# A change to a kernel

A Trainium2 kernel in raw Bass. Each change is traced through the code before it is run; then its result is given, and at the end why.

## The reference

~~~python
import numpy as np
import jax
import jax.numpy as jnp
def _softmax(x, axis=-1):
    return jax.nn.softmax(x, axis=axis)
def _gelu(x):
    return jax.nn.gelu(x, approximate=True)
def _silu(x):
    return jax.nn.silu(x)
def _sigmoid(x):
    return jax.nn.sigmoid(x)
def _layernorm(x, axis=-1, eps=1e-05):
    m = jnp.mean(x, axis=axis, keepdims=True)
    v = jnp.var(x, axis=axis, keepdims=True)
    return (x - m) / jnp.sqrt(v + eps)
def _scatter_add(tgt, idx, src, axis=0):
    return tgt.at[idx].add(src)
def _segment_sum(src, seg, n):
    return jax.ops.segment_sum(src, seg, n)
kernel_name = 'mk_adj_resnorm_d1_adj_r2_ab6410'
def setup_inputs(seed: int=0):
    np.random.seed(seed)
    _w = jnp.asarray
    def _rec_inputs():
        import jax
        import jax.numpy as jnp
        _gk = jax.random.key(seed)
        x = 7.22e-05 + 1 * jax.random.normal(jax.random.fold_in(_gk, 1), (8, 2048, 128), jnp.float32)
        _a = jax.random.bernoulli(jax.random.fold_in(_gk, 2), 0.0078125, (2048, 2048))
        _a = jnp.logical_or(_a, jnp.swapaxes(_a, -1, -2))
        _a = jnp.logical_or(_a, jnp.eye(2048, dtype=bool))
        _af = _a.astype(jnp.float32)
        _af = _af * jax.random.uniform(jax.random.fold_in(_gk, 3), (2048, 2048), jnp.float32, 0.05, 0.119748)
        adj = _af
        return (x, adj)
    x, adj = _rec_inputs()
    def _L0_gnn_setup():
        import jax, jax.numpy as jnp
        import numpy as np
        B, N, F_IN, F_OUT = (8, 2048, 128, 128)
        key = jax.random.key(seed)
        k1, k2, k3 = jax.random.split(key, 3)
        H = jax.random.normal(k1, (B, N, F_IN), dtype=jnp.float32)
        W = jax.random.normal(k2, (F_IN, F_OUT), dtype=jnp.float32) * (1.0 / np.sqrt(F_IN))
        A = jax.random.normal(k3, (N, N), dtype=jnp.float32) * (1.414 * np.sqrt(2.0 / (N + N)))
        return {'H': H, 'W': W, 'A': A}
    _L0_gnn_all = _L0_gnn_setup()
    _L0_gnn_in = {k: v for k, v in _L0_gnn_all.items() if k in ('W',)}
    del _L0_gnn_all
    return {'x': x, 'adj': adj, 'L0_gnn_W': _L0_gnn_in['W']}
def reference(x, adj, L0_gnn_W):
    import jax
    import jax.numpy as jnp
    def _L0_gnn_ref(H, W, A):
        import jax, jax.numpy as jnp
        import numpy as np
        B, N, F_IN, F_OUT = (8, 2048, 128, 128)
        HW = jnp.einsum('bnf,fo->bno', H, W)
        A_norm = jax.nn.relu((A + A.T) * 0.5)
        D = jnp.sum(A_norm, axis=1)
        D_safe = jnp.where(D > 0, D, 1.0)
        d_inv_sqrt = jnp.where(D > 0, D_safe ** (-0.5), 0.0)
        DAD = d_inv_sqrt[:, None] * A_norm * d_inv_sqrt[None, :]
        L_norm = jnp.eye(N, dtype=H.dtype) - DAD
        out = jnp.einsum('nm,bmo->bno', L_norm, HW)
        return jax.nn.relu(out)
    x = _layernorm(x + _L0_gnn_ref(x, L0_gnn_W, adj), axis=-1)
    return x
_drawn_inputs = setup_inputs
def setup_inputs(seed=0):
    import zlib
    import numpy as np
    out = dict(_drawn_inputs(seed))
    spreads = {}
    factors = {}
    for name, (base, spread) in spreads.items():
        noise = np.random.default_rng([zlib.crc32(name.encode()), seed]).standard_normal(out[name].shape)
        drawn = base * np.exp(spread * noise) if base else spread * noise
        out[name] = jnp.asarray(drawn.astype(out[name].dtype))
    for name, factor in factors.items():
        out[name] = (out[name] * factor).astype(out[name].dtype)
    return out
~~~

## The kernel

This version passes the check below.

~~~python
from contextlib import ExitStack
import concourse.bass as bass
from concourse import mybir
B, N, F = 8, 2048, 128
P = 128
TILES = N // P
HALF_B = B // 2
HALF = HALF_B * F
HALVES = 2 * TILES
EPS = 1e-5
L_SCALE = 2.0 ** 15
HW_TOP = 2.0 ** 13
QUARTER = TILES // 4
SPLIT_EARLY = 16
def triangle():
    return [(i, j0, min(4, i + 1 - j0)) for i in range(TILES) for j0 in range(0, i + 1, 4)]
def gcn_layernorm(nc, x, adj, w, out):
    f32, f16, i32 = mybir.dt.float32, mybir.dt.float16, mybir.dt.int32
    ALU, ACT, AX = mybir.AluOpType, mybir.ActivationFunctionType, mybir.AxisListType
    x_tiles = x.rearrange("b (t p) f -> t p b f", p=P)
    out_tiles = out.rearrange("b (t p) f -> t p b f", p=P)
    adj_tiles = adj.rearrange("(t p) n -> t p n", p=P)
    GROUPS = triangle()
    MIRRORED = [k for k, (i, j0, nb) in enumerate(GROUPS) if j0 < i]
    ctx = ExitStack()
    with ctx:
        def sb(name, shape, dt):
            return ctx.enter_context(nc.sbuf_tensor(name, shape, dt))
        def sem(name):
            return ctx.enter_context(nc.semaphore(name))
        S = sb("S", [P, TILES, N], f32)
        H = sb("H", [P, HALVES + 2, HALF], f32)
        Hs = H[:, :, :].bitcast(f16)
        Lh = sb("Lh", [P, TILES, P], f16)
        Ll = sb("Ll", [P, TILES, P], f16)
        ident = sb("ident", [P, P], f32)
        ones = sb("ones", [P, P], f32)
        w_sb = sb("w_sb", [P, F], f32)
        diag = sb("diag", [P, 4, P], f32)
        peak = sb("peak", [P, HALVES], f32)
        peak1 = sb("peak1", [P, 1], f32)
        peakrow = sb("peakrow", [1, P], f32)
        peakall = sb("peakall", [1, 1], f32)
        power = sb("power", [P, 1], f32)
        inverse = sb("inverse", [P, 1], f32)
        hw_scale = sb("hw_scale", [P, 1], f32)
        unscale = sb("unscale", [P, 1], f32)
        rowpart = sb("rowpart", [P, TILES, 4], f32)
        dlow = sb("dlow", [P, TILES], f32)
        dhigh = sb("dhigh", [P, TILES], f32)
        deg = sb("deg", [P, TILES], f32)
        degs = sb("degs", [P, TILES], f32)
        droot = sb("droot", [P, TILES], f32)
        dinv = sb("dinv", [P, TILES], f32)
        dtmp = sb("dtmp", [P, TILES], f32)
        dneg = sb("dneg", [P, TILES], f32)
        conv = sb("conv", [P, B * F], f32)
        stats = sb("stats", [P, B, 6], f32)
        mv = sb("mv", [P, B, 2], f32)
        var = sb("var", [P, B], f32)
        std = sb("std", [P, B], f32)
        rstd = sb("rstd", [P, B], f32)
        ntmp = sb("ntmp", [P, B], f32)
        epsc = sb("epsc", [P, 1], f32)
        bank = [ctx.enter_context(nc.psum_tensor(f"bank{n}", [P, HALF], f32)) for n in range(8)]
        turned = bank[0:4]
        second = bank[4:6]
        colsum = bank[6][:, 0:TILES * TILES].rearrange("p (j i) -> p j i", i=TILES)
        misc = bank[7]
        product = bank[0:4]
        drow = bank[4:8]
        def x_stage(t):
            return S[:, 7 + t // 2, (t % 2) * B * F:(t % 2 + 1) * B * F].rearrange("p (b f) -> p b f", b=B)
        def xT_stage(k):
            return S[:, TILES - 1, (k % 4) * HALF:(k % 4 + 1) * HALF]
        def columns(t):
            return S[:, :, bass.ds(t * P, P)]
        w_loaded = sem("w_loaded")
        x_loaded = [sem(f"x_loaded{t}") for t in range(TILES)]
        adj_loaded = [sem(f"adj_loaded{i}") for i in range(TILES)]
        consts = sem("consts")
        x_turned = sem("x_turned")
        xT_copied = sem("xT_copied")
        hw_done = sem("hw_done")
        hw_kept = sem("hw_kept")
        peak_kept = sem("peak_kept")
        peak_step = sem("peak_step")
        peak_turned = sem("peak_turned")
        peak_spread = sem("peak_spread")
        scale_ready = sem("scale_ready")
        hw_high = sem("hw_high")
        hw_low = sem("hw_low")
        adj_turned = sem("adj_turned")
        sums_done = sem("sums_done")
        relu_done = sem("relu_done")
        s_turned = sem("s_turned")
        mirrored_dve = sem("mirrored_dve")
        mirrored_act = sem("mirrored_act")
        deg_step = sem("deg_step")
        deg_ready = sem("deg_ready")
        root_done = sem("root_done")
        diag_ready = sem("diag_ready")
        drow_ready = sem("drow_ready")
        l_step = sem("l_step")
        l_ready = sem("l_ready")
        l_high = sem("l_high")
        l_low = sem("l_low")
        quarter_used = sem("quarter_used")
        conv_used = sem("conv_used")
        relu_out = sem("relu_out")
        res_loaded = [sem("res_loaded_even"), sem("res_loaded_odd")]
        n_step = sem("n_step")
        var_ready = sem("var_ready")
        std_ready = sem("std_ready")
        out_ready = sem("out_ready")
        stored = sem("stored")
        def early(k):
            return MIRRORED.index(k) % 3 != 2
        def copied_before(k, by_dve):
            return sum(early(m) == by_dve for m in MIRRORED if m < k)
        block = ctx.enter_context(nc.Block())
        @block.sync
        def _(sp):
            sp.dma_start(x_stage(0), x_tiles[0]).then_inc(x_loaded[0], 16)
            sp.dma_start(w_sb[:, :], w).then_inc(w_loaded, 16)
            for t in range(1, TILES):
                sp.dma_start(x_stage(t), x_tiles[t]).then_inc(x_loaded[t], 16)
            for i in range(TILES):
                if i == TILES - 1:
                    sp.wait_ge(hw_done, HALVES)
                elif i >= 7:
                    sp.wait_ge(x_turned, 4 * (i - 6))
                sp.dma_start(S[:, i, :], adj_tiles[i]).then_inc(adj_loaded[i], 16)
            def residual(t, parity):
                sp.wait_ge(l_high, 4 * t + 4)
                sp.wait_ge(l_low, 4 * t + 4)
                sp.dma_start(columns(t)[:, 0:B, :], x_tiles[bass.ds(t, 1)].rearrange("t p b f -> (t p) b f"))\
                  .then_inc(res_loaded[parity], 16)
            def store(t):
                sp.wait_ge(out_ready, t + 1)
                sp.dma_start(out_tiles[bass.ds(t, 1)].rearrange("t p b f -> (t p) b f"), columns(t)[:, B:2 * B, :])\
                  .then_inc(stored, 16)
            residual(0, 0)
            residual(1, 1)
            store(0)
            with sp.Fori(1, TILES - 2, 2) as t:
                residual(t + 1, 0)
                store(t)
                residual(t + 2, 1)
                store(t + 1)
            store(TILES - 1)
            sp.wait_ge(stored, 16 * TILES)
        @block.gpsimd
        def _(pool):
            nc.gpsimd.memset(ident[:, :], 0.0).then_inc(consts, 1)
            nc.gpsimd.memset(ones[:, :], 1.0).then_inc(consts, 1)
            nc.gpsimd.memset(rowpart[:, :, :], 0.0).then_inc(consts, 1)
            nc.gpsimd.memset(epsc[:, :], EPS).then_inc(consts, 1)
            pool.wait_ge(consts, 4)
            nc.gpsimd.affine_select(out=ident[:, :], in_=ident[:, :], compare_op=ALU.not_equal, fill=1.0,
                                    base=0, pattern=[[-1, P]], channel_multiplier=1).then_inc(consts, 1)
        @block.tensor
        def _(pe):
            pe.wait_ge(consts, 5)
            pe.wait_ge(w_loaded, 16)
            def turn_x(k):
                t, half = divmod(k, 2)
                pe.wait_ge(x_loaded[t], 16)
                if k >= 4:
                    pe.wait_ge(xT_copied, k - 3)
                for b in range(HALF_B):
                    last = nc.tensor.transpose(turned[k % 4][:, b * P:(b + 1) * P],
                                               x_stage(t)[:, half * HALF_B + b, :], ident[:, :])
                last.then_inc(x_turned, 1)
            def times_w(k):
                pe.wait_ge(xT_copied, k + 1)
                if k >= 2:
                    pe.wait_ge(peak_kept, k - 1)
                for b in range(HALF_B):
                    last = nc.tensor.matmul(second[k % 2][:, b * F:(b + 1) * F], xT_stage(k)[:, b * P:(b + 1) * P],
                                            w_sb[:, :], start=True, stop=True)
                last.then_inc(hw_done, 1)
            for k in range(HALVES + 2):
                if k < HALVES:
                    turn_x(k)
                if k >= 2:
                    times_w(k - 2)
            pe.wait_ge(peak_step, 1)
            nc.tensor.transpose(misc[0:1, 0:P], peak1[:, :], ident[:, :]).then_inc(peak_turned, 1)
            pe.wait_ge(peak_step, 2)
            nc.tensor.matmul(misc[:, P:P + 1], ones[0:1, :], peakall[:, :], start=True, stop=True)\
              .then_inc(peak_spread, 1)
            def turn_adj(k):
                i, j0, nb = GROUPS[k]
                pe.wait_ge(adj_loaded[j0 + nb - 1], 16)
                if k >= 4:
                    pe.wait_ge(sums_done, k - 3)
                else:
                    pe.wait_ge(xT_copied, HALVES - 3 + k)
                for n in range(nb):
                    last = nc.tensor.transpose(turned[k % 4][:, n * P:(n + 1) * P],
                                               S[:, j0 + n, i * P:(i + 1) * P], ident[:, :])
                last.then_inc(adj_turned, 1)
            def turn_s(k):
                m = MIRRORED.index(k)
                i, j0, nb = GROUPS[k]
                pe.wait_ge(relu_done, k + 1)
                if m >= 2:
                    b4 = MIRRORED[m - 2]
                    pe.wait_ge(mirrored_dve if early(b4) else mirrored_act, copied_before(b4, early(b4)) + 1)
                else:
                    pe.wait_ge(peak_kept, HALVES)
                for n in range(min(nb, i - j0)):
                    block_ij = S[:, i, (j0 + n) * P:(j0 + n + 1) * P]
                    nc.tensor.transpose(second[m % 2][:, n * P:(n + 1) * P], block_ij, ident[:, :])
                    last = nc.tensor.matmul(colsum[:, j0 + n, i:i + 1], block_ij, ones[:, 0:1],
                                            start=True, stop=True)
                last.then_inc(s_turned, 1)
            pe.wait_ge(peak_step, 3)
            for k in range(len(GROUPS) + 2):
                if k < len(GROUPS):
                    turn_adj(k)
                if k - 2 in MIRRORED:
                    turn_s(k - 2)
            def spread_d(q):
                pe.wait_ge(diag_ready, q + 1)
                nc.tensor.matmul(drow[q][:, :], ones[:, :], diag[:, :, :].rearrange("p t n -> p (t n)"),
                                 start=True, stop=True).then_inc(drow_ready, 1)
            for q in range(4):
                spread_d(q)
            def quarter(t, parity, q, first):
                pe.wait_ge(l_low, 4 * t + q + 1)
                if first:
                    pe.wait_ge(hw_low, 2 * QUARTER * (q + 1))
                for m in range(q * QUARTER, (q + 1) * QUARTER):
                    for left, part in ((Lh, 0), (Lh, 1), (Ll, 0)):
                        for half in range(2):
                            right = Hs[:, 2 * m + half, part * HALF:(part + 1) * HALF]
                            last = nc.tensor.matmul(product[2 * parity + half][:, :], left[:, m, :], right,
                                                    start=(m == 0 and left is Lh and part == 0),
                                                    stop=(m == TILES - 1 and left is Ll))
                last.then_inc(quarter_used, 1)
            def tile(t, parity, first=False, reuse=True):
                if reuse:
                    pe.wait_ge(relu_out, 2 * t - 2)
                for q in range(4):
                    quarter(t, parity, q, first)
            tile(0, 0, first=True, reuse=False)
            tile(1, 1, reuse=False)
            with pe.Fori(2, TILES - 1, 2) as t:
                tile(t, 0)
                tile(t + 1, 1)
        @block.scalar
        def _(act):
            for k in range(HALVES):
                act.wait_ge(x_turned, k + 1)
                if k >= 4:
                    act.wait_ge(hw_done, k - 3)
                nc.scalar.activation(xT_stage(k), turned[k % 4][:, :], ACT.Copy).then_inc(xT_copied, 1)
            def high(k):
                if k >= 2:
                    act.wait_ge(hw_low, k - 1)
                nc.scalar.activation(Hs[:, k, 0:HALF], H[:, k + 2, :], ACT.Copy, scale=hw_scale[:, :])\
                  .then_inc(hw_high, 1)
            def relu(k):
                i, j0, nb = GROUPS[k]
                area = S[:, i, j0 * P:(j0 + nb) * P]
                act.wait_ge(sums_done, k + 1)
                nc.scalar.activation(area, area, ACT.Relu, scale=0.5, accum_out=rowpart[:, i, j0 // 4:j0 // 4 + 1])\
                  .then_inc(relu_done, 1)
            def mirror(k):
                i, j0, nb = GROUPS[k]
                m, nb = MIRRORED.index(k), min(nb, i - j0)
                act.wait_ge(s_turned, m + 1)
                nc.scalar.activation(S[:, j0:j0 + nb, i * P:(i + 1) * P],
                                     second[m % 2][:, 0:nb * P].rearrange("p (t n) -> p t n", n=P), ACT.Copy)\
                  .then_inc(mirrored_act, 1)
            act.wait_ge(consts, 5)
            split = 0
            for k in range(len(GROUPS) + 3):
                if k < len(GROUPS):
                    relu(k)
                if k - 3 in MIRRORED and not early(k - 3):
                    mirror(k - 3)
                if k == 3:
                    act.wait_ge(scale_ready, 1)
                if k >= 3 and k % 2 and split < SPLIT_EARLY:
                    high(split)
                    split += 1
            act.wait_ge(deg_ready, 1)
            nc.scalar.activation(droot[:, :], degs[:, :], ACT.Sqrt).then_inc(root_done, 1)
            def l_highs(t, first=False):
                act.wait_ge(l_ready, t + 1)
                for q in range(4):
                    if not first:
                        act.wait_ge(quarter_used, 4 * t + q - 3)
                    nc.scalar.activation(Lh[:, q * QUARTER:(q + 1) * QUARTER, :],
                                         columns(t)[:, q * QUARTER:(q + 1) * QUARTER, :], ACT.Copy)\
                      .then_inc(l_high, 1)
            def norm(t, parity, reuse=True):
                if reuse:
                    act.wait_ge(conv_used, t)
                act.wait_ge(peak_step, 7)
                act.wait_ge(quarter_used, 4 * t + 4)
                for half in range(2):
                    nc.scalar.activation(conv[:, half * HALF:(half + 1) * HALF], product[2 * parity + half][:, :],
                                         ACT.Relu, scale=unscale[:, :]).then_inc(relu_out, 1)
                act.wait_ge(var_ready, t + 1)
                nc.scalar.activation(std[:, :], var[:, :], ACT.Sqrt).then_inc(std_ready, 1)
            l_highs(0, first=True)
            for k in range(split, HALVES):
                high(k)
            l_highs(1)
            norm(0, 0, reuse=False)
            with act.Fori(1, TILES - 2, 2) as t:
                l_highs(t + 1)
                norm(t, 1)
                l_highs(t + 2)
                norm(t + 1, 0)
            norm(TILES - 1, 1)
        @block.vector
        def _(dve):
            for k in range(HALVES):
                dve.wait_ge(hw_done, k + 1)
                nc.vector.tensor_copy(H[:, k + 2, :], second[k % 2][:, :]).then_inc(hw_kept, 1)
                nc.vector.tensor_reduce(peak[:, k:k + 1], second[k % 2][:, :], AX.X, ALU.max,
                                        apply_absolute_value=True).then_inc(peak_kept, 1)
            dve.wait_ge(peak_kept, HALVES)
            nc.vector.tensor_reduce(peak1[:, :], peak[:, :], AX.X, ALU.max).then_inc(peak_step, 1)
            dve.wait_ge(peak_turned, 1)
            nc.vector.tensor_reduce(peakall[:, :], misc[0:1, 0:P], AX.X, ALU.max).then_inc(peak_step, 1)
            nc.vector.memset(bank[6][:, :], 0.0).then_inc(peak_step, 1)
            dve.wait_ge(peak_spread, 1)
            nc.vector.tensor_scalar(power[:, :], misc[:, P:P + 1], 2.0 ** -100, 2.0 ** 126, ALU.max, ALU.min)\
              .then_inc(peak_step, 1)
            dve.wait_ge(peak_step, 4)
            nc.vector.tensor_scalar(power[:, :].bitcast(i32), power[:, :].bitcast(i32), 0x7F800000, None,
                                    ALU.bitwise_and).then_inc(peak_step, 1)
            dve.wait_ge(peak_step, 5)
            nc.vector.tensor_scalar(inverse[:, :].bitcast(i32), power[:, :].bitcast(i32), -1.0,
                                    float(254 << 23), ALU.mult, ALU.add).then_inc(peak_step, 1)
            nc.vector.tensor_scalar(unscale[:, :], power[:, :], 1.0 / (HW_TOP * L_SCALE), None, ALU.mult)\
              .then_inc(peak_step, 1)
            dve.wait_ge(peak_step, 7)
            nc.vector.tensor_scalar(hw_scale[:, :], inverse[:, :], HW_TOP, None, ALU.mult).then_inc(scale_ready, 1)
            def low(k):
                dve.wait_ge(hw_high, k + 1)
                nc.vector.scalar_tensor_tensor(out=Hs[:, k, HALF:2 * HALF], in0=H[:, k + 2, :],
                                               scalar=hw_scale[:, :], in1=Hs[:, k, 0:HALF],
                                               op0=ALU.mult, op1=ALU.subtract).then_inc(hw_low, 1)
            def add(k):
                i, j0, nb = GROUPS[k]
                area = S[:, i, j0 * P:(j0 + nb) * P]
                dve.wait_ge(adj_loaded[i], 16)
                dve.wait_ge(adj_turned, k + 1)
                nc.vector.tensor_tensor(area, area, turned[k % 4][:, 0:nb * P], ALU.add).then_inc(sums_done, 1)
            def mirror(k):
                i, j0, nb = GROUPS[k]
                m, nb = MIRRORED.index(k), min(nb, i - j0)
                dve.wait_ge(s_turned, m + 1)
                nc.vector.tensor_copy(S[:, j0:j0 + nb, i * P:(i + 1) * P],
                                      second[m % 2][:, 0:nb * P].rearrange("p (t n) -> p t n", n=P))\
                  .then_inc(mirrored_dve, 1)
            split = 0
            dve.wait_ge(scale_ready, 1)
            for k in range(len(GROUPS) + 3):
                if k < len(GROUPS):
                    add(k)
                if k - 3 in MIRRORED and early(k - 3):
                    mirror(k - 3)
                if k >= 3 and k % 2 and split < SPLIT_EARLY:
                    low(split)
                    split += 1
            dve.wait_ge(relu_done, len(GROUPS))
            nc.vector.tensor_reduce(dlow[:, :], rowpart[:, :, :], AX.X, ALU.add).then_inc(deg_step, 1)
            dve.wait_ge(s_turned, len(MIRRORED))
            nc.vector.tensor_reduce(dhigh[:, :], colsum, AX.X, ALU.add).then_inc(deg_step, 1)
            dve.wait_ge(deg_step, 2)
            nc.vector.tensor_tensor(deg[:, :], dlow[:, :], dhigh[:, :], ALU.add).then_inc(deg_step, 1)
            dve.wait_ge(deg_step, 3)
            nc.vector.scalar_tensor_tensor(out=degs[:, :], in0=deg[:, :], scalar=0.0, in1=deg[:, :],
                                           op0=ALU.is_le, op1=ALU.add).then_inc(deg_ready, 1)
            dve.wait_ge(root_done, 1)
            nc.vector.reciprocal(dinv[:, :], droot[:, :]).then_inc(deg_step, 1)
            dve.wait_ge(deg_step, 4)
            nc.vector.tensor_tensor(dtmp[:, :], dinv[:, :], dinv[:, :], ALU.mult).then_inc(deg_step, 1)
            dve.wait_ge(deg_step, 5)
            nc.vector.tensor_tensor(dtmp[:, :], dtmp[:, :], degs[:, :], ALU.mult).then_inc(deg_step, 1)
            dve.wait_ge(deg_step, 6)
            nc.vector.tensor_scalar(dtmp[:, :], dtmp[:, :], -0.5, 1.5, ALU.mult, ALU.add).then_inc(deg_step, 1)
            dve.wait_ge(deg_step, 7)
            nc.vector.tensor_tensor(dinv[:, :], dinv[:, :], dtmp[:, :], ALU.mult).then_inc(deg_step, 1)
            dve.wait_ge(deg_step, 8)
            nc.vector.scalar_tensor_tensor(out=dinv[:, :], in0=deg[:, :], scalar=0.0, in1=dinv[:, :],
                                           op0=ALU.is_gt, op1=ALU.mult).then_inc(deg_step, 1)
            dve.wait_ge(deg_step, 9)
            nc.vector.tensor_scalar(dneg[:, :], dinv[:, :], -L_SCALE, None, ALU.mult).then_inc(deg_step, 1)
            dve.wait_ge(deg_step, 10)
            for q in range(4):
                if q:
                    dve.wait_ge(drow_ready, q)
                nc.vector.tensor_tensor(diag[:, :, :], ident[:, :].unsqueeze(1).to_broadcast([P, 4, P]),
                                        dneg[:, 4 * q:4 * q + 4].unsqueeze(2).to_broadcast([P, 4, P]), ALU.mult)\
                  .then_inc(diag_ready, 1)
            dve.wait_ge(drow_ready, 4)
            def l_tile(t, q, r):
                cols = columns(t)
                nc.vector.tensor_tensor(cols, cols, dinv[:, :].unsqueeze(2).to_broadcast([P, TILES, P]), ALU.mult)\
                  .then_inc(l_step, 1)
                dve.wait_ge(l_step, t * 2 + 1)
                nc.vector.tensor_tensor(cols, cols,
                                        drow[q][:, r * P:(r + 1) * P].unsqueeze(1).to_broadcast([P, TILES, P]),
                                        ALU.mult).then_inc(l_step, 1)
                dve.wait_ge(l_step, t * 2 + 2)
                dblock = S[:, bass.ds(t, 1), bass.ds(t * P, P)].rearrange("p o n -> p (o n)")
                nc.vector.scalar_tensor_tensor(out=dblock, in0=ident[:, :], scalar=L_SCALE, in1=dblock,
                                               op0=ALU.mult, op1=ALU.add).then_inc(l_ready, 1)
            def l_lows(t):
                for q in range(4):
                    dve.wait_ge(l_high, 4 * t + q + 1)
                    part = slice(q * QUARTER, (q + 1) * QUARTER)
                    nc.vector.tensor_tensor(Ll[:, part, :], columns(t)[:, part, :], Lh[:, part, :], ALU.subtract)\
                      .then_inc(l_low, 1)
            N_STEPS = 7
            def norm(t):
                cols = columns(t)
                n0 = t * N_STEPS
                dve.wait_ge(relu_out, 2 * t + 2)
                dve.wait_ge(res_loaded[t % 2], 16 * (t // 2 + 1))
                nc.vector.tensor_tensor(cols[:, B:2 * B, :], conv[:, :].rearrange("p (b f) -> p b f", f=F),
                                        cols[:, 0:B, :], ALU.add).then_inc(conv_used, 1)
                dve.wait_ge(conv_used, t + 1)
                for b in range(B):
                    last = nc.vector.bn_stats(stats[:, b, :], cols[:, B + b, :])
                last.then_inc(n_step, 1)
                dve.wait_ge(n_step, n0 + 1)
                for b in range(B):
                    last = nc.vector.bn_aggr(mv[:, b, :], stats[:, b, :])
                last.then_inc(n_step, 1)
                dve.wait_ge(n_step, n0 + 2)
                nc.vector.tensor_scalar(var[:, :], mv[:, :, 1], EPS, None, ALU.add).then_inc(var_ready, 1)
                dve.wait_ge(std_ready, t + 1)
                nc.vector.reciprocal(rstd[:, :], std[:, :]).then_inc(n_step, 1)
                dve.wait_ge(n_step, n0 + 3)
                nc.vector.tensor_tensor(ntmp[:, :], rstd[:, :], rstd[:, :], ALU.mult).then_inc(n_step, 1)
                dve.wait_ge(n_step, n0 + 4)
                nc.vector.tensor_tensor(ntmp[:, :], ntmp[:, :], var[:, :], ALU.mult).then_inc(n_step, 1)
                dve.wait_ge(n_step, n0 + 5)
                nc.vector.tensor_scalar(ntmp[:, :], ntmp[:, :], -0.5, 1.5, ALU.mult, ALU.add).then_inc(n_step, 1)
                dve.wait_ge(n_step, n0 + 6)
                nc.vector.tensor_tensor(rstd[:, :], rstd[:, :], ntmp[:, :], ALU.mult).then_inc(n_step, 1)
                dve.wait_ge(n_step, n0 + 7)
                for b in range(B):
                    last = nc.vector.tensor_scalar(cols[:, B + b, :], cols[:, B + b, :], mv[:, b, 0:1],
                                                   rstd[:, b:b + 1], ALU.subtract, ALU.mult)
                last.then_inc(out_ready, 1)
            l_tile(0, 0, 0)
            l_lows(0)
            for k in range(split, HALVES):
                low(k)
            for r in range(1, 4):
                l_tile(r, 0, r)
                l_lows(r)
                norm(r - 1)
            for q in range(1, 4):
                for r in range(4):
                    l_tile(4 * q + r, q, r)
                    l_lows(4 * q + r)
                    norm(4 * q + r - 1)
            norm(TILES - 1)
def kernel(x, adj, L0_gnn_W):
    import numpy as np
    import concourse.bacc as bacc
    from concourse.bass_utils import run_bass_kernel_spmd
    nc = bacc.Bacc("TRN2", target_bir_lowering=False, num_devices=1, dynamic_dma_scratch_size=1024)
    arrays, args = {}, []
    for name, a in (("x", x), ("adj", adj), ("L0_gnn_W", L0_gnn_W)):
        a = np.ascontiguousarray(a)
        arrays[f"in_{name}"] = a
        args.append(nc.dram_tensor(f"in_{name}", a.shape, mybir.dt.from_np(a.dtype), kind="ExternalInput").ap())
    args.append(nc.dram_tensor("out", (B, N, F), mybir.dt.float32, kind="ExternalOutput").ap())
    gcn_layernorm(nc, *args)
    return run_bass_kernel_spmd(nc, [arrays], core_ids=[0]).results[0]["out"]
~~~

## The check

Each version is built for the chip and then run in the instruction-level simulator with its race detector on. The run must end, and the outputs must be finite and agree with the reference within bounds. A version can fail by a data race, a semaphore race, a deadlock, NaN or inf, wrong values, a read of memory that it has not written, or a refusal by the build. The simulator fills memory that was never written with NaN and refuses most reads of bytes that still belong to an earlier tile.

## Change 1, to the kernel above

~~~diff
--- before.py
+++ after.py
@@ -10,7 +10,9 @@
 EPS = 1e-5
 L_SCALE = 2.0 ** 15
 HW_TOP = 2.0 ** 13
+LAG = 2
 QUARTER = TILES // 4
+SECOND = 3
 SPLIT_EARLY = 16
 def triangle():
     return [(i, j0, min(4, i + 1 - j0)) for i in range(TILES) for j0 in range(0, i + 1, 4)]
@@ -31,8 +33,10 @@
         S = sb("S", [P, TILES, N], f32)
         H = sb("H", [P, HALVES + 2, HALF], f32)
         Hs = H[:, :, :].bitcast(f16)
-        Lh = sb("Lh", [P, TILES, P], f16)
-        Ll = sb("Ll", [P, TILES, P], f16)
+        L16 = sb("L16", [P, 2, TILES, P], f16)
+        Lh, Ll = L16[:, 0], L16[:, 1]
+        above = L16[:, :, :, :].rearrange("p a t n -> p (a t n)").bitcast(f32)\
+                               .rearrange("p (t n) -> p t n", n=P)
         ident = sb("ident", [P, P], f32)
         ones = sb("ones", [P, P], f32)
         w_sb = sb("w_sb", [P, F], f32)
@@ -62,11 +66,12 @@
         rstd = sb("rstd", [P, B], f32)
         ntmp = sb("ntmp", [P, B], f32)
         epsc = sb("epsc", [P, 1], f32)
+        warm = sb("warm", [P, 1], f32)
         bank = [ctx.enter_context(nc.psum_tensor(f"bank{n}", [P, HALF], f32)) for n in range(8)]
         turned = bank[0:4]
-        second = bank[4:6]
-        colsum = bank[6][:, 0:TILES * TILES].rearrange("p (j i) -> p j i", i=TILES)
+        second = bank[4:4 + SECOND]
         misc = bank[7]
+        lastsum = misc[:, 2 * P:2 * P + TILES]
         product = bank[0:4]
         drow = bank[4:8]
         def x_stage(t):
@@ -94,8 +99,10 @@
         sums_done = sem("sums_done")
         relu_done = sem("relu_done")
         s_turned = sem("s_turned")
+        last_summed = sem("last_summed")
         mirrored_dve = sem("mirrored_dve")
         mirrored_act = sem("mirrored_act")
+        above_summed = sem("above_summed")
         deg_step = sem("deg_step")
         deg_ready = sem("deg_ready")
         root_done = sem("root_done")
@@ -116,8 +123,9 @@
         stored = sem("stored")
         def early(k):
             return MIRRORED.index(k) % 3 != 2
-        def copied_before(k, by_dve):
-            return sum(early(m) == by_dve for m in MIRRORED if m < k)
+        def wait_mirrored(engine, k):
+            before = sum(early(m) == early(k) for m in MIRRORED if m < k)
+            engine.wait_ge(mirrored_dve if early(k) else mirrored_act, before + 1)
         block = ctx.enter_context(nc.Block())
         @block.sync
         def _(sp):
@@ -159,6 +167,14 @@
             pool.wait_ge(consts, 4)
             nc.gpsimd.affine_select(out=ident[:, :], in_=ident[:, :], compare_op=ALU.not_equal, fill=1.0,
                                     base=0, pattern=[[-1, P]], channel_multiplier=1).then_inc(consts, 1)
+            nc.gpsimd.memset(above, 0.0).then_inc(above_summed, 1)
+            for m, k in enumerate(MIRRORED[:-4]):
+                i, j0, nb = GROUPS[k]
+                area = above[:, j0:j0 + min(nb, i - j0), :]
+                wait_mirrored(pool, k)
+                pool.wait_ge(above_summed, m + 1)
+                nc.gpsimd.tensor_tensor(area, area, S[:, j0:j0 + min(nb, i - j0), i * P:(i + 1) * P], ALU.add)\
+                  .then_inc(above_summed, 1)
         @block.tensor
         def _(pe):
             pe.wait_ge(consts, 5)
@@ -174,10 +190,10 @@
                 last.then_inc(x_turned, 1)
             def times_w(k):
                 pe.wait_ge(xT_copied, k + 1)
-                if k >= 2:
-                    pe.wait_ge(peak_kept, k - 1)
+                if k >= SECOND:
+                    pe.wait_ge(hw_kept, k - SECOND + 1)
                 for b in range(HALF_B):
-                    last = nc.tensor.matmul(second[k % 2][:, b * F:(b + 1) * F], xT_stage(k)[:, b * P:(b + 1) * P],
+                    last = nc.tensor.matmul(second[k % SECOND][:, b * F:(b + 1) * F], xT_stage(k)[:, b * P:(b + 1) * P],
                                             w_sb[:, :], start=True, stop=True)
                 last.then_inc(hw_done, 1)
             for k in range(HALVES + 2):
@@ -205,23 +221,28 @@
                 m = MIRRORED.index(k)
                 i, j0, nb = GROUPS[k]
                 pe.wait_ge(relu_done, k + 1)
-                if m >= 2:
-                    b4 = MIRRORED[m - 2]
-                    pe.wait_ge(mirrored_dve if early(b4) else mirrored_act, copied_before(b4, early(b4)) + 1)
+                if m >= SECOND:
+                    wait_mirrored(pe, MIRRORED[m - SECOND])
                 else:
-                    pe.wait_ge(peak_kept, HALVES)
+                    pe.wait_ge(hw_kept, HALVES)
                 for n in range(min(nb, i - j0)):
                     block_ij = S[:, i, (j0 + n) * P:(j0 + n + 1) * P]
-                    nc.tensor.transpose(second[m % 2][:, n * P:(n + 1) * P], block_ij, ident[:, :])
-                    last = nc.tensor.matmul(colsum[:, j0 + n, i:i + 1], block_ij, ones[:, 0:1],
-                                            start=True, stop=True)
-                last.then_inc(s_turned, 1)
-            pe.wait_ge(peak_step, 3)
-            for k in range(len(GROUPS) + 2):
+                    last = nc.tensor.transpose(second[m % SECOND][:, n * P:(n + 1) * P], block_ij, ident[:, :])
+                if i == TILES - 1:
+                    last.then_inc(s_turned, 1)
+                    for n in range(min(nb, i - j0)):
+                        block_ij = S[:, i, (j0 + n) * P:(j0 + n + 1) * P]
+                        last = nc.tensor.matmul(lastsum[:, j0 + n:j0 + n + 1], block_ij, ones[:, 0:1],
+                                                start=True, stop=True)
+                    last.then_inc(last_summed, 1)
+                else:
+                    last.then_inc(s_turned, 1)
+            pe.wait_ge(peak_step, 4)
+            for k in range(len(GROUPS) + LAG):
                 if k < len(GROUPS):
                     turn_adj(k)
-                if k - 2 in MIRRORED:
-                    turn_s(k - 2)
+                if k - LAG in MIRRORED:
+                    turn_s(k - LAG)
             def spread_d(q):
                 pe.wait_ge(diag_ready, q + 1)
                 nc.tensor.matmul(drow[q][:, :], ones[:, :], diag[:, :, :].rearrange("p t n -> p (t n)"),
@@ -252,11 +273,20 @@
                 tile(t + 1, 1)
         @block.scalar
         def _(act):
+            act.wait_ge(consts, 5)
+            nc.scalar.activation(warm[:, :], epsc[:, :], ACT.Sqrt)
+            def keep_hw(k):
+                act.wait_ge(hw_done, k + 1)
+                nc.scalar.activation(H[:, k + 2, :], second[k % SECOND][:, :], ACT.Copy).then_inc(hw_kept, 1)
             for k in range(HALVES):
                 act.wait_ge(x_turned, k + 1)
                 if k >= 4:
                     act.wait_ge(hw_done, k - 3)
                 nc.scalar.activation(xT_stage(k), turned[k % 4][:, :], ACT.Copy).then_inc(xT_copied, 1)
+                if k >= 2:
+                    keep_hw(k - 2)
+            keep_hw(HALVES - 2)
+            keep_hw(HALVES - 1)
             def high(k):
                 if k >= 2:
                     act.wait_ge(hw_low, k - 1)
@@ -273,15 +303,14 @@
                 m, nb = MIRRORED.index(k), min(nb, i - j0)
                 act.wait_ge(s_turned, m + 1)
                 nc.scalar.activation(S[:, j0:j0 + nb, i * P:(i + 1) * P],
-                                     second[m % 2][:, 0:nb * P].rearrange("p (t n) -> p t n", n=P), ACT.Copy)\
+                                     second[m % SECOND][:, 0:nb * P].rearrange("p (t n) -> p t n", n=P), ACT.Copy)\
                   .then_inc(mirrored_act, 1)
-            act.wait_ge(consts, 5)
             split = 0
-            for k in range(len(GROUPS) + 3):
+            for k in range(len(GROUPS) + LAG + 1):
+                if k - LAG - 1 in MIRRORED and not early(k - LAG - 1):
+                    mirror(k - LAG - 1)
                 if k < len(GROUPS):
                     relu(k)
-                if k - 3 in MIRRORED and not early(k - 3):
-                    mirror(k - 3)
                 if k == 3:
                     act.wait_ge(scale_ready, 1)
                 if k >= 3 and k % 2 and split < SPLIT_EARLY:
@@ -321,15 +350,14 @@
         @block.vector
         def _(dve):
             for k in range(HALVES):
-                dve.wait_ge(hw_done, k + 1)
-                nc.vector.tensor_copy(H[:, k + 2, :], second[k % 2][:, :]).then_inc(hw_kept, 1)
-                nc.vector.tensor_reduce(peak[:, k:k + 1], second[k % 2][:, :], AX.X, ALU.max,
+                dve.wait_ge(hw_kept, k + 1)
+                nc.vector.tensor_reduce(peak[:, k:k + 1], H[:, k + 2, :], AX.X, ALU.max,
                                         apply_absolute_value=True).then_inc(peak_kept, 1)
             dve.wait_ge(peak_kept, HALVES)
             nc.vector.tensor_reduce(peak1[:, :], peak[:, :], AX.X, ALU.max).then_inc(peak_step, 1)
             dve.wait_ge(peak_turned, 1)
             nc.vector.tensor_reduce(peakall[:, :], misc[0:1, 0:P], AX.X, ALU.max).then_inc(peak_step, 1)
-            nc.vector.memset(bank[6][:, :], 0.0).then_inc(peak_step, 1)
+            nc.vector.memset(lastsum, 0.0).then_inc(peak_step, 1)
             dve.wait_ge(peak_spread, 1)
             nc.vector.tensor_scalar(power[:, :], misc[:, P:P + 1], 2.0 ** -100, 2.0 ** 126, ALU.max, ALU.min)\
               .then_inc(peak_step, 1)
@@ -359,43 +387,47 @@
                 m, nb = MIRRORED.index(k), min(nb, i - j0)
                 dve.wait_ge(s_turned, m + 1)
                 nc.vector.tensor_copy(S[:, j0:j0 + nb, i * P:(i + 1) * P],
-                                      second[m % 2][:, 0:nb * P].rearrange("p (t n) -> p t n", n=P))\
+                                      second[m % SECOND][:, 0:nb * P].rearrange("p (t n) -> p t n", n=P))\
                   .then_inc(mirrored_dve, 1)
             split = 0
             dve.wait_ge(scale_ready, 1)
-            for k in range(len(GROUPS) + 3):
+            for k in range(len(GROUPS) + LAG + 1):
+                if k - LAG - 1 in MIRRORED and early(k - LAG - 1):
+                    mirror(k - LAG - 1)
                 if k < len(GROUPS):
                     add(k)
-                if k - 3 in MIRRORED and early(k - 3):
-                    mirror(k - 3)
+                if k == len(GROUPS) - 1:
+                    dve.wait_ge(above_summed, 1 + len(MIRRORED) - 4)
+                    nc.vector.tensor_reduce(dhigh[:, :], above, AX.X, ALU.add).then_inc(deg_step, 1)
                 if k >= 3 and k % 2 and split < SPLIT_EARLY:
                     low(split)
                     split += 1
             dve.wait_ge(relu_done, len(GROUPS))
             nc.vector.tensor_reduce(dlow[:, :], rowpart[:, :, :], AX.X, ALU.add).then_inc(deg_step, 1)
-            dve.wait_ge(s_turned, len(MIRRORED))
-            nc.vector.tensor_reduce(dhigh[:, :], colsum, AX.X, ALU.add).then_inc(deg_step, 1)
             dve.wait_ge(deg_step, 2)
             nc.vector.tensor_tensor(deg[:, :], dlow[:, :], dhigh[:, :], ALU.add).then_inc(deg_step, 1)
             dve.wait_ge(deg_step, 3)
+            dve.wait_ge(last_summed, 4)
+            nc.vector.tensor_tensor(deg[:, :], deg[:, :], lastsum, ALU.add).then_inc(deg_step, 1)
+            dve.wait_ge(deg_step, 4)
             nc.vector.scalar_tensor_tensor(out=degs[:, :], in0=deg[:, :], scalar=0.0, in1=deg[:, :],
                                            op0=ALU.is_le, op1=ALU.add).then_inc(deg_ready, 1)
             dve.wait_ge(root_done, 1)
             nc.vector.reciprocal(dinv[:, :], droot[:, :]).then_inc(deg_step, 1)
-            dve.wait_ge(deg_step, 4)
+            dve.wait_ge(deg_step, 5)
             nc.vector.tensor_tensor(dtmp[:, :], dinv[:, :], dinv[:, :], ALU.mult).then_inc(deg_step, 1)
-            dve.wait_ge(deg_step, 5)
+            dve.wait_ge(deg_step, 6)
             nc.vector.tensor_tensor(dtmp[:, :], dtmp[:, :], degs[:, :], ALU.mult).then_inc(deg_step, 1)
-            dve.wait_ge(deg_step, 6)
+            dve.wait_ge(deg_step, 7)
             nc.vector.tensor_scalar(dtmp[:, :], dtmp[:, :], -0.5, 1.5, ALU.mult, ALU.add).then_inc(deg_step, 1)
-            dve.wait_ge(deg_step, 7)
+            dve.wait_ge(deg_step, 8)
             nc.vector.tensor_tensor(dinv[:, :], dinv[:, :], dtmp[:, :], ALU.mult).then_inc(deg_step, 1)
-            dve.wait_ge(deg_step, 8)
+            dve.wait_ge(deg_step, 9)
             nc.vector.scalar_tensor_tensor(out=dinv[:, :], in0=deg[:, :], scalar=0.0, in1=dinv[:, :],
                                            op0=ALU.is_gt, op1=ALU.mult).then_inc(deg_step, 1)
-            dve.wait_ge(deg_step, 9)
+            dve.wait_ge(deg_step, 10)
             nc.vector.tensor_scalar(dneg[:, :], dinv[:, :], -L_SCALE, None, ALU.mult).then_inc(deg_step, 1)
-            dve.wait_ge(deg_step, 10)
+            dve.wait_ge(deg_step, 11)
             for q in range(4):
                 if q:
                     dve.wait_ge(drow_ready, q)
~~~

### Trace

1. The diff, hunk by hunk.
- Constants: `LAG = 2`, `SECOND = 3`.
- `Lh`, `Ll` become halves of `L16`. `above` is an f32 view of the same bytes.
- `warm` is a new [P, 1] tile. `second` is banks 4, 5, 6. `colsum` goes. `lastsum` is `misc[:, 256:272]`, in bank 7.
- Semaphores `last_summed` and `above_summed` are new, and `wait_mirrored` replaces `copied_before`.
- Pool: a memset of `above`, then 32 adds from mirrored blocks of `S`.
- PE: `times_w` and `turn_s` rotate three banks and wait on `hw_kept`. Row 15 sums go to `lastsum`. The wait before the adjacency loop is `peak_step` 4.
- ACT: the `consts` wait moves up, a warm Sqrt is added, and `keep_hw` takes the copy into `H`. Mirrors come before relus.
- DVE: peaks are read from `H`, the memset is of `lastsum`, `dhigh` is reduced from `above`, and one `deg` addition is new.

2. View sizes. `L16` holds 2·16·128·2 = 8192 bytes per partition and `above` holds 16·128·4 = 8192, so they match. Growth is 4 bytes. Who writes first? Pool writes zeros and sums. `Lh` is written by `l_highs(0)` after `l_ready` 1. That follows the DVE wait `above_summed` 33 and, through `deg_step`, the `dhigh` reduce that reads `above`. Closed.

3. Warm Sqrt. `act.wait_ge(consts, 5)` covers the memset of `epsc`, and nothing reads `warm`. The relus' accumulator tile `rowpart` is covered by the same wait. Closed.

4. Three banks in `times_w`. At k = 3 bank 4 is reused, and the wait is `hw_kept` 1, from `keep_hw(0)`. At k = 17 bank 6 is reused after `hw_kept` 15, which is `keep_hw(14)`, also bank 6. At k = 31 the wait is 29, for `keep_hw(28)`. DVE no longer reads these banks. Counts match.

5. Can ACT and PE block each other in the first phase? ACT trip k copies xT(k), then waits `hw_done` k-1, which is `times_w(k-2)`. PE issues that in trip k, after `turn_x(k)`. It needs `xT_copied` k-1 and `hw_kept` k-4, both from earlier ACT work. At k = 2, `times_w(0)` needs `xT_copied` 1. The tail calls for 30 and 31 match PE trips 32 and 33. No cycle.

6. Peak reads. DVE waits `hw_kept` k+1 and reads `H[:, k+2, :]`, just written by ACT. `high` later writes over H, but only after `scale_ready`, which follows all the peaks. Closed.

7. Bank 7 during the scale chain. PE transposes into `misc[0:1, 0:P]`, and DVE waits `peak_turned` and reduces with `peak_step` 2. DVE next issues `nc.vector.memset(lastsum, 0.0).then_inc(peak_step, 1)`, with no wait before it. PE, released by `pe.wait_ge(peak_step, 2)`, issues `nc.tensor.matmul(misc[:, P:P + 1], ones[0:1, :], peakall[:, :], ...)`. Both write bank 7 on all four quadrants: columns 256..271 against column 128.
Does anything order them? The matmul's wait is met before the memset increments to 3. The memset does not wait for `peak_spread`, because `dve.wait_ge(peak_spread, 1)` comes after it. The later `pe.wait_ge(peak_step, 4)` is after the matmul. Neither direction is ordered. Previously the memset was of `bank[6]`, a different bank. The Trainium skill's PSUM page says a TensorE write and a VectorE write in one bank and quadrant collide even at disjoint columns, and that guarding must be by bank and quadrant. This is a bank conflict with no edge.

8. Is the value of `lastsum` harmed in the ordinary schedule? The matmul's start flag clears bits, not data, so column 15 keeps its zero and columns 0..14 are overwritten by later start matmuls. The fault is the access conflict rather than arithmetic.

9. Groups: 40 in all, 36 mirrored. Mirrors with m % 3 == 2 go to ACT, so bank 6 is always ACT's and banks 4, 5 are DVE's. `turn_s` with m = 3 waits for mirror 0 through `wait_mirrored`: `mirrored_dve` 1. m = 35 waits for mirror 32, also index % 3 == 2: `mirrored_act` 11. For m < 3, `hw_kept` 32 frees the banks. Closed.

10. Loop order. DVE or ACT trip k runs mirror(k-3) first, needing PE trip k-1. That trip's `turn_adj(k-1)` needs `sums_done` k-4, and `turn_s(k-3)` needs `relu_done` k-2. Both come from trips before k. Mirror m-3 belongs to a group at least three earlier, so its trip is no later than the number of the group being turned. At trip 39 DVE waits `above_summed` 33. The last add needs MIRRORED[31] = 35, copied in trip 38. No cycle.

11. Pool counts: memset gives 1 and add m waits m+1, so the end is 33 = 1 + 36 - 4. Each add waits for its mirror and for the previous add, which the GPSIMD page requires only across cores and which holds here. Its operands are all SBUF and f32. `S` is next rewritten by `l_tile`, after 33. Closed.

12. Row 15: groups 36..39 have 4, 4, 4, 3 blocks, giving columns 0..14, and four increments of `last_summed`. DVE waits 4 before reading `lastsum` with one PSUM input, and `l_tile` overwrites `S` only afterwards. The sum over rows of block (15, j) lands on j's partitions, the missing upper part. Rows below 15 come from `above`. The degree is complete.

13. `deg_step`: dhigh 1, dlow 2, deg 3, deg 4, reciprocal 5, then 6, 7, 8, 9, 10 and dneg 11. The waits 5 to 11 agree. `spread_d(3)` reuses bank 7 long after the `lastsum` read. `spread_d(2)` reuses bank 6 after `root_done`, which ACT, strict FIFO, issues behind its last mirror.

14. Weighing. The arithmetic, counts and queues all close. The one place left open is step 7: the memset of `lastsum` and the power-spreading matmul touch bank 7 with no order between them. The forecast is a data race of the bank-conflict kind, early in the run. The uncertainty is whether the detector counts disjoint columns of one bank when the two short accesses may not coincide.

Verdict before the run: it fails with a data race (chance of passing: 36 in 100).

### Result

The version failed with a data race.

~~~text
PsumBankConflict: PSUM bank conflict (core 0): PE WRITE(bank7) and the earlier DVE WRITE(bank7) both use PSUM bank 7, partitions 0-31, and nothing orders them: the earlier instruction is DVE instruction #35 and engine PE is only synchronized with DVE instructions through #34.
Prior Instruction I-2080 : DVE Memset out=[dt.float32@bank7_set+256:[[512, 128], [1, 16]]] mode=Const constant=0  update:S[peak_step]++1
Current Instruction I-663 :  PE Matmult wait:S[peak_step]>=2 out=[dt.float32@bank7_set+128:[[512, 128], [1, 1]]] in=[dt.float32@peakall_set:[[1, 1], [1, 1]], dt.float32@ones_set:[[128, 1], [1, 128]]] start_tensor_calc=True stop_tensor_calc=True tile_size=(32, 128) tile_position=(0, 0)  update:S[peak_spread]++1
~~~

## Trying a fix

Step 7 found it: DVE instruction #35 is the `lastsum` memset at `bank7_set+256`, the PE `Matmult` writes `+128`, and PE knows DVE only through #34, the `peakall` reduce. The memset must follow `peak_spread` 1; swapping the two lines leaves every count unchanged.

~~~diff
--- before.py
+++ after.py
@@ -358,6 +358,6 @@
             dve.wait_ge(peak_turned, 1)
             nc.vector.tensor_reduce(peakall[:, :], misc[0:1, 0:P], AX.X, ALU.max).then_inc(peak_step, 1)
+            dve.wait_ge(peak_spread, 1)
             nc.vector.memset(lastsum, 0.0).then_inc(peak_step, 1)
-            dve.wait_ge(peak_spread, 1)
             nc.vector.tensor_scalar(power[:, :], misc[:, P:P + 1], 2.0 ** -100, 2.0 ** 126, ALU.max, ALU.min)\
               .then_inc(peak_step, 1)
~~~

The matmul needs only `peak_step` 2, from the `peakall` reduce, so the memset behind `peak_spread` adds no cycle. It still gives count 3 and `power` count 4, and PE waits for 4 before the adjacency loop, so the row 15 sums come later. The memset and the read of column 128 share an engine and touch different columns. The remaining risk is a fault further on that the early stop hid, in the new Pool sums or mirrors. Chance of passing: 88 in 100.

The patched version passed the check.

The run confirms that the patched version passes the check; it was not run on a chip. The patch cures the fault: the clear now waits for the matmul. "The memset must follow `peak_spread` 1" says too much: raising PE's wait from `peak_step` 2 to 3 would also order the pair.

## Why change 1 failed

Ordering in PSUM goes by bank and quadrant, not by column, as the Trainium skill's PSUM page has it. Before the change the clear was of `bank[6]`, and `pe.wait_ge(peak_step, 3)` came before the first `colsum` matmul. On a chip an overlap in time can raise `PSUM_COLLISION`, status 1004, and mostly drop the VectorE write, which could leave column 15 stale (not run).

The trace in hindsight. The forecast was right. Step 7 decided it, and the edge that it found missing in both directions is the one the message reports. The result settles step 14's doubt whether disjoint columns of one bank count: they do, and a missing order is enough. Step 8 holds for the ordinary schedule it names; a collision on a chip could drop the memset. The patched version keeps the other paths that the trace closed (three-bank rotation, Pool sums, `deg_step` up to 11) and passed.

To carry over. When a PSUM scratch area moves into a bank that another engine already uses, check that each access to the area, its clearing write included, is ordered with every other engine's accesses to that bank and quadrant, even where the columns are disjoint.
